# Packing two head-quads per PSUM evacuation in the attention-output path, moving the input normalisation from ScalarE to GpSimd, and trimming the gather matrix

A Trainium2 kernel in raw Bass, reviewed for correctness before it was run.

## The reference

~~~python
import numpy as np
import jax
import jax.numpy as jnp
def _softmax(x, axis=-1):
    return jax.nn.softmax(x, axis=axis)
def _gelu(x):
    return jax.nn.gelu(x, approximate=True)
def _silu(x):
    return jax.nn.silu(x)
def _sigmoid(x):
    return jax.nn.sigmoid(x)
def _layernorm(x, axis=-1, eps=1e-05):
    m = jnp.mean(x, axis=axis, keepdims=True)
    v = jnp.var(x, axis=axis, keepdims=True)
    return (x - m) / jnp.sqrt(v + eps)
def _scatter_add(tgt, idx, src, axis=0):
    return tgt.at[idx].add(src)
def _segment_sum(src, seg, n):
    return jax.ops.segment_sum(src, seg, n)
kernel_name = 'mk_prb_d1_jaxref_r8_989fe9'
def setup_inputs(seed: int=0):
    np.random.seed(seed)
    _w = jnp.asarray
    def _L0_attn_setup():
        import jax, jax.numpy as jnp
        import numpy as np
        H = 16
        TOPK_RATIO = 0.05
        LN_EPS = 1e-05
        def _layernorm(t, gamma, beta):
            mu = t.mean(-1, keepdims=True)
            var = t.var(-1, keepdims=True)
            return (t - mu) * jax.lax.rsqrt(var + LN_EPS) * gamma + beta
        key = jax.random.key(seed)
        ks = jax.random.split(key, 4)
        B, N, C = (2, 256, 128)
        x = jax.random.normal(ks[0], (B, N, C), dtype=jnp.float32)
        Wqkv = jax.random.normal(ks[1], (3 * C, C), dtype=jnp.float32) * (1.0 / np.sqrt(C))
        Wproj = jax.random.normal(ks[2], (C, C), dtype=jnp.float32) * (1.0 / np.sqrt(C))
        return {'x': x, 'Wqkv': Wqkv, 'bqkv': jnp.zeros((3 * C,), jnp.float32), 'q_gamma': jnp.ones((C // H,), jnp.float32), 'q_beta': jnp.zeros((C // H,), jnp.float32), 'k_gamma': jnp.ones((C // H,), jnp.float32), 'k_beta': jnp.zeros((C // H,), jnp.float32), 'alpha': jnp.full((H,), 0.5, jnp.float32), 'Wproj': Wproj, 'bproj': jnp.zeros((C,), jnp.float32)}
    _L0_attn_in = _L0_attn_setup()
    def _L0_ffn_setup():
        import jax, jax.numpy as jnp
        import numpy as np
        NUM_OPS, B, T, D = (8, 8, 64, 128)
        key = jax.random.key(seed)
        k1, k2, k3, k4 = jax.random.split(key, 4)
        x = jax.random.normal(k1, (B, T, D), dtype=jnp.float32)
        W = jax.random.normal(k2, (NUM_OPS, D, D), dtype=jnp.float32) * 0.02
        b = jnp.zeros((NUM_OPS, D), dtype=jnp.float32)
        logits = 0.001 * jax.random.normal(k3, (NUM_OPS,), dtype=jnp.float32)
        u = jax.random.uniform(k4, (NUM_OPS,), dtype=jnp.float32, minval=1e-06, maxval=1.0 - 1e-06)
        return {'x': x, 'W': W, 'b': b, 'logits': logits, 'u': u}
    _L0_ffn_in = _L0_ffn_setup()
    _d = {'L0_attn_x': _L0_attn_in['x'], 'L0_attn_Wqkv': _L0_attn_in['Wqkv'], 'L0_attn_bqkv': _L0_attn_in['bqkv'], 'L0_attn_q_gamma': _L0_attn_in['q_gamma'], 'L0_attn_q_beta': _L0_attn_in['q_beta'], 'L0_attn_k_gamma': _L0_attn_in['k_gamma'], 'L0_attn_k_beta': _L0_attn_in['k_beta'], 'L0_attn_alpha': _L0_attn_in['alpha'], 'L0_attn_Wproj': _L0_attn_in['Wproj'], 'L0_attn_bproj': _L0_attn_in['bproj'], 'L0_ffn_W': _L0_ffn_in['W'], 'L0_ffn_b': _L0_ffn_in['b'], 'L0_ffn_logits': _L0_ffn_in['logits'], 'L0_ffn_u': _L0_ffn_in['u']}
    _x0 = _d['L0_attn_x']
    _d['L0_attn_x'] = jax.random.normal(jax.random.fold_in(jax.random.key(seed), 1), (32, 256, 128), dtype=_x0.dtype)
    del _x0
    return _d
def reference(L0_attn_x, L0_attn_Wqkv, L0_attn_bqkv, L0_attn_q_gamma, L0_attn_q_beta, L0_attn_k_gamma, L0_attn_k_beta, L0_attn_alpha, L0_attn_Wproj, L0_attn_bproj, L0_ffn_W, L0_ffn_b, L0_ffn_logits, L0_ffn_u):
    def _L0_attn_ref(x, Wqkv, bqkv, q_gamma, q_beta, k_gamma, k_beta, alpha, Wproj, bproj):
        import jax, jax.numpy as jnp
        import numpy as np
        H = 16
        TOPK_RATIO = 0.05
        LN_EPS = 1e-05
        def _layernorm(t, gamma, beta):
            mu = t.mean(-1, keepdims=True)
            var = t.var(-1, keepdims=True)
            return (t - mu) * jax.lax.rsqrt(var + LN_EPS) * gamma + beta
        B, N, C = x.shape
        D = C // H
        qkv = (x @ Wqkv.T + bqkv).reshape(B, N, 3, H, D).transpose(2, 0, 3, 1, 4)
        q, k, v = (qkv[0], qkv[1], qkv[2])
        q = _layernorm(q, q_gamma, q_beta)
        k = _layernorm(k, k_gamma, k_beta)
        scores = jnp.einsum('bhnd,bhmd->bhnm', q, k) / jnp.sqrt(jnp.float32(D))
        aw = jax.nn.softmax(scores, axis=-1)
        topk = max(1, int(N * TOPK_RATIO))
        kth = jax.lax.top_k(aw, topk)[0][..., -1:]
        mask = (aw >= kth).astype(aw.dtype)
        aws = aw * mask
        aws = aws / (aws.sum(-1, keepdims=True) + 1e-08)
        o_s = jnp.einsum('bhnm,bhmd->bhnd', aws, v)
        qf = jax.nn.softmax(q, axis=-1)
        kf = jax.nn.softmax(k, axis=-1)
        kv = jnp.einsum('bhnd,bhne->bhde', kf, v)
        z = jnp.einsum('bhnd,bhd->bhn', qf, kf.sum(axis=2))
        o_l = jnp.einsum('bhnd,bhde->bhne', qf, kv) / (z[..., None] + 1e-06)
        a = jax.nn.sigmoid(alpha).reshape(1, H, 1, 1)
        o = (a * o_s + (1.0 - a) * o_l).transpose(0, 2, 1, 3).reshape(B, N, C)
        return o @ Wproj.T + bproj
    def _L0_ffn_ref(x, W, b, logits, u):
        import jax, jax.numpy as jnp
        import numpy as np
        NUM_OPS, B, T, D = (8, 8, 64, 128)
        gumbel = -jnp.log(-jnp.log(u))
        idx = jnp.argmax(jax.nn.log_softmax(logits) + gumbel)
        out = jnp.einsum('btd,de->bte', x, W[idx]) + b[idx]
        return out
    x = L0_attn_x
    xn = _layernorm(x, axis=-1)
    x = x + _L0_attn_ref(xn, L0_attn_Wqkv, L0_attn_bqkv, L0_attn_q_gamma, L0_attn_q_beta, L0_attn_k_gamma, L0_attn_k_beta, L0_attn_alpha, L0_attn_Wproj, L0_attn_bproj) + _L0_ffn_ref(xn, L0_ffn_W, L0_ffn_b, L0_ffn_logits, L0_ffn_u)
    return x
_drawn_inputs = setup_inputs
def setup_inputs(seed=0):
    import zlib
    import numpy as np
    out = dict(_drawn_inputs(seed))
    spreads = {'L0_attn_bqkv': (0.0, 0.1),
     'L0_attn_q_gamma': (1.0, 0.2),
     'L0_attn_q_beta': (0.0, 0.1),
     'L0_attn_k_gamma': (1.0, 0.2),
     'L0_attn_k_beta': (0.0, 0.8),
     'L0_attn_alpha': (0.5, 0.6),
     'L0_attn_bproj': (0.0, 0.1),
     'L0_ffn_b': (0.0, 0.1)}
    factors = {}
    for name, (base, spread) in spreads.items():
        noise = np.random.default_rng([zlib.crc32(name.encode()), seed]).standard_normal(out[name].shape)
        drawn = base * np.exp(spread * noise) if base else spread * noise
        out[name] = jnp.asarray(drawn.astype(out[name].dtype))
    for name, factor in factors.items():
        out[name] = (out[name] * factor).astype(out[name].dtype)
    return out
~~~

## The kernel before

This version passed the check below.

Parts that the change does not touch are left out, as marked.

~~~python
from contextlib import ExitStack
import numpy as np
import concourse.bass as bass
from concourse import mybir
F32 = mybir.dt.float32
BF16 = mybir.dt.bfloat16
ALU = mybir.AluOpType
ACT = mybir.ActivationFunctionType
AX_X = mybir.AxisListType.X
P = 128
H = 16
D = 8
C = H * D
N = 256
NT = N // P
TOPK = max(1, int(N * 0.05))
LN_EPS = 1e-5
SUM_EPS = 1e-8
SHARE_MIN = 1e-20
Z_EPS = 1e-6
SIDE_SCALE = float(np.float32(D) ** -0.25)
UNITS = H // 2
TILES = 4
QUADS = H // 4
VW = 32
VA = D + 1
REMOVED = -1.0
HUGE = float(2 ** 40)
PARTS = 3
SLOTS = [(0, 0), (0, 1), (0, 2), (1, 0), (1, 1), (1, 2), (2, 0), (2, 1)]
SLOTS_OF = ((slice(0, 3), slice(3, 6), slice(6, 8)), (slice(0, 8, 3), slice(1, 8, 3), slice(2, 8, 3)))
ROWS = len(SLOTS) * D
POOL_TILES = (3, 2, 4, 3, 4, 3, 3, 2)
POOL_SUM = sum(POOL_TILES)
POOL_UPTO = tuple(sum(POOL_TILES[:v]) for v in range(UNITS + 1))
RING = 8
FIRST = 4
XRING = 4
STEPS = 5
GROUPS = 2 * NT * H
def wait(engine, semaphore, value):
    if isinstance(value, int) and value <= 0:
        return None
    return engine.wait_ge(semaphore, value)
def wait_alone(engine, semaphore, value, passed):
    w = wait(engine, semaphore, value)
    if w is not None:
        w.then_inc(passed, 1)
def build(nc, x, Wqkv, bqkv, q_gamma, q_beta, k_gamma, k_beta, alpha, Wproj, bproj, W, bW, logits, u, y):
    B = x.shape[0]
    OPS = W.shape[0]
# ... lines 52 to 55 left out
    scratch = nc.dram_tensor("part_slots", (2, H * ROWS, N), BF16, kind="Internal").ap()
    x_t = x.rearrange("b (t p) c -> b p t c", p=P)
    y_t = y.rearrange("b (t p) c -> b p t c", p=P)
    def exists(batch):
        return not isinstance(batch, int) or 0 <= batch < B
    with ExitStack() as ctx:
        def sb(name, shape, dt=F32):
            return ctx.enter_context(nc.sbuf_tensor(name, shape, dt))
        def ps(name, shape, dt=F32):
            return ctx.enter_context(nc.psum_tensor(name, shape, dt))
        def sem(name):
            return ctx.enter_context(nc.semaphore(name))
        ident = sb("ident", [P, P])
        minus_huge = sb("minus_huge", [P, P], BF16)
        minus_one = sb("minus_one", [P, P], BF16)
        gather = sb("gather", [P, P])
        eps_ident = sb("eps_ident", [P, P])
        own_head = sb("own_head", [P, H, VA])
        ones_row = sb("ones_row", [1, P])
        eps_row = sb("eps_row", [1, H, VA])
        w_in = sb("w_in", [P, 4, P])
        w_qk = sb("w_qk", [P, 2 * C])
        w_v = sb("w_v", [P, C])
        w_proj = sb("w_proj", [P, C])
        w_mean = sb("w_mean", [P, 2 * H])
        b_row = sb("b_row", [PARTS, 3 * C])
        b_mean = sb("b_mean", [PARTS, 2 * H])
        b_out = sb("b_out", [PARTS, C])
# ... lines 84 to 130 left out
        sums_rec, lin_rec, k_rec = (over_rec[:, i * NT * H:(i + 1) * NT * H] for i in range(3))
        lin = sb("lin", [P, 2, NT, C])
        x_res = sb("x_res", [P, NT, C])
        top = sb("top", [P, 2, TILES, 9])
        drop = sb("drop", [P, 2, TILES, 9])
        e8 = sb("e8", [P, 2, TILES, 8])
        next8 = sb("next8", [P, RING, TILES, 8])
        rest = sb("rest", [P, TILES, N])
        e = sb("e", [P, RING, TILES, N])
        below = sb("below", [P, RING, TILES, N], BF16)
        kept = sb("kept", [P, 4, 2, NT, N])
        z = sb("z", [P, 2, NT, H])
        oT = sb("oT", [P, 2, QUADS, N])
        o_sparse = sb("o_sparse", [P, NT, C])
        osT = sb("osT", [P, N])
        out_sb = sb("out_sb", [P, NT, C])
        score_ps = ps("score_ps", [P, 2, 2, NT, N])
        turn_ps = ps("turn_ps", [P, 2, NT, N])
        pv_ps = ps("pv_ps", [P, 512])
        work_ps = ps("work_ps", [P, 512])
        names = """wqk_loaded wvp_loaded bq_loaded gb_loaded gate_loaded ops_loaded even_x_loaded odd_x_loaded res_loaded y_stored
            pool_const pool_step gather_ready ident_ready setup_p setup_q gate_step
            wqk_copied w_vpT wvp_copied wqk_ready bqk_ready gb_ready gate_diff gate_logs mix_ready wv_ready bv_ready head_ready bout_ready
            scores_ready top_ready rest_ready next_ready drop_ready e8_ready waits_passed
            exp_done below_pool below_act turn_ready turn_copied pv_ready pv_copied
# ... lines 156 to 168 left out
        def _(sp):
            sp.dma_start(x_sb[:, 0], x_t[0]).then_inc(x_loaded[0], 16)
            sp.dma_start(b_row[:, :], bqkv.partition_broadcast(PARTS)).then_inc(s["bq_loaded"], 16)
            sp.dma_start(mix[:, 0, :], alpha.partition_broadcast(P)).then_inc(s["gate_loaded"], 16)
# ... lines 173 to 175 left out
            sp.dma_start(w_in[:, 3, :], Wproj).then_inc(s["wvp_loaded"], 16)
            sp.dma_start(x_sb[:, 1], x_t[1]).then_inc(x_loaded[1], 16)
            for i, (g_in, b_in) in enumerate(((q_gamma, q_beta), (k_gamma, k_beta))):
                sp.dma_start(gamma_in[:, i, :], g_in.partition_broadcast(P)).then_inc(s["gb_loaded"], 16)
# ... lines 180 to 183 left out
            def store(it):
                if exists(it - 2):
                    wait_alone(sp, s["y_ready"], it - 1, s["waits_passed"])
                    sp.dma_start(y_t[it - 2], out_sb[:]).then_inc(s["y_stored"], 16)
            def body(it, par, xr):
                nxt = 1 - par
                if exists(it + 3) and not (isinstance(it, int) and it < -1):
# ... lines 191 to 195 left out
                if exists(it + 1):
                    wait_alone(sp, s["first_loaded"], 32 * (it + 1), s["waits_passed"])
                    wait_alone(sp, s["slots_loaded"], 32 * (it + 1), s["waits_passed"])
                    for p in range(PARTS):
                        wait_alone(sp, s["part_ready"], PARTS * (it + 1) + p + 1, s["waits_passed"])
                        for side in range(2):
                            slots = SLOTS_OF[side][p]
                            n = len(range(len(SLOTS))[slots])
                            dst = scratch[side].rearrange("(c s) n -> c s n", c=C)[:, slots]
                            sp.dma_start(dst, part[:, p, side, :].unsqueeze(1).to_broadcast([P, n, N])).then_inc(
                                s["slots_written"], 16)
                    wait_alone(sp, s["slots_written"], 16 * 2 * PARTS * (it + 2), s["waits_passed"])
                    wait_alone(sp, s["scores_ready"], UNITS * it, s["waits_passed"])
                    for units, loaded in ((slice(0, FIRST), "first_loaded"), (slice(FIRST, UNITS), "slots_loaded")):
                        for side, dst in enumerate((q_slots, k_slots)):
                            sp.dma_start(dst[:, nxt, units],
                                         scratch[side].rearrange("(g p) n -> p g n", p=P)[:, units]).then_inc(
                                             s[loaded], 16)
                store(it)
# ... lines 215 to 217 left out
        def _(pool):
            def select(out, op, fill, base_, pattern, mult, n):
                pool.wait_ge(s["pool_step"], n)
                return nc.gpsimd.affine_select(out=out, in_=out, compare_op=op, fill=fill, base=base_,
                                               pattern=pattern, channel_multiplier=mult)
            nc.gpsimd.memset(ident[:], 0.0).then_inc(s["pool_step"], 1)
            select(ident[:], ALU.not_equal, 1.0, 0, [[-1, P]], 1, 1).then_inc(s["ident_ready"], 1)
            nc.gpsimd.memset(minus_huge[:], 0.0).then_inc(s["pool_step"], 1)
            nc.gpsimd.memset(own_head[:], 1.0).then_inc(s["pool_step"], 1)
            nc.gpsimd.memset(ones_row[:], 1.0).then_inc(s["pool_const"], 1)
            nc.gpsimd.memset(ones3[:], 1.0).then_inc(s["gather_ready"], 1)
            nc.gpsimd.memset(v_aug[:], 0.0).then_inc(s["pool_step"], 1)
            select(minus_huge[:], ALU.not_equal, -HUGE, 0, [[-1, P]], 1, 4).then_inc(s["pool_const"], 1)
            select(own_head[:], ALU.is_ge, 0.0, 0, [[-D, H], [0, VA]], 1, 4).then_inc(s["pool_step"], 1)
            select(own_head[:], ALU.is_ge, 0.0, D - 1, [[D, H], [0, VA]], -1, 5).then_inc(s["pool_const"], 1)
            for par in range(2):
                nc.gpsimd.memset(v_aug[:, par, :, :, D:VA], 1.0).then_inc(s["pool_const"], 1)
            nc.gpsimd.memset(top[:], 0.0).then_inc(s["pool_const"], 1)
            nc.gpsimd.memset(eps_row[:], 0.0).then_inc(s["pool_step"], 1)
            pool.wait_ge(s["pool_step"], 6)
            nc.gpsimd.memset(eps_row[:, :, D:VA], Z_EPS).then_inc(s["pool_const"], 1)
            nc.gpsimd.memset(gather[:], 0.0).then_inc(s["pool_step"], 1)
            nc.gpsimd.memset(minus_one[:], 0.0).then_inc(s["pool_step"], 1)
            used = gather[:, 0:4 * VA].rearrange("p (j e) -> p j e", e=VA)
            spare = gather[:, 4 * VA:].rearrange("p (j e) -> p j e", e=VW - VA)
            select(used, ALU.not_equal, 1.0, 0, [[-VW, 4], [-1, VA]], 1, 7).then_inc(s["gather_ready"], 1)
            select(spare, ALU.not_equal, 1.0, -VA, [[-VW, 4], [-1, VW - VA]], 1, 7).then_inc(s["gather_ready"], 1)
            select(minus_one[:], ALU.not_equal, -1.0, 0, [[-1, P]], 1, 8).then_inc(s["gather_ready"], 1)
            pool.wait_ge(s["pool_const"], 7)
            gb = gamma[:].rearrange("p a h d -> p (a h d)")
            bb = beta[:].rearrange("p a h d -> p (a h d)")
            def halves(ap):
                return ap.rearrange("p (t f) -> p t f", t=NT)
            def heads(ap):
                return ap.rearrange("p (g d) -> p g d", d=D)
            def spread(ap):
                return ap.unsqueeze(2).to_broadcast([P, NT * 2 * H, D])
            def refine(it):
                lo = 0 if exists(it + 1) else GROUPS
                hi = GROUPS + NT if exists(it + 2) else GROUPS
                n = STEPS * (it + 2)
                v, r, half, out = (rsqrt[:, i, lo:hi] for i in range(4))
                pool.wait_ge(s["rsqrt_ready"], 2 * (it + 3))
                nc.gpsimd.tensor_tensor(half, half, v, ALU.mult).then_inc(s["newton"], 1)
                wait_alone(pool, s["newton"], n + 1, s["waits_passed"])
                nc.gpsimd.tensor_scalar(half, half, -1.0, 1.5, ALU.mult, ALU.add).then_inc(s["newton"], 1)
                pool.wait_ge(s["newton"], n + 2)
                nc.gpsimd.tensor_tensor(out, r, half, ALU.mult).then_inc(s["newton"], 1)
            def shift(it):
                n = STEPS * (it + 2)
                pool.wait_ge(s["newton"], n + 3)
                nc.gpsimd.tensor_tensor(x_shift[:, 0], moments[:, GROUPS:, 0], rsqrt[:, 3, GROUPS:],
                                        ALU.mult).then_inc(s["newton"], 1)
                wait_alone(pool, s["newton"], n + 4, s["waits_passed"])
                nc.gpsimd.tensor_scalar(x_shift[:, 1], x_shift[:, 0], -1.0, None, ALU.mult).then_inc(s["newton"], 1)
            def normalise(it, n):
                if n == 0:
                    pool.wait_ge(s["raw_ready"], it + 2)
                    pool.wait_ge(s["newton"], STEPS * (it + 2) + 3)
                    nc.gpsimd.tensor_tensor(heads(qk_a[:]), heads(qk_raw[:]), spread(rsqrt[:, 3, 0:GROUPS]),
                                            ALU.mult).then_inc(s["n_step"], 1)
                else:
                    pool.wait_ge(s["n_step"], 2 * (it + 1) + n)
                    dst, src, other, op, done = (
                        (qk_b, qk_a, gb, ALU.mult, "n_step"), (qkn, qk_b, bb, ALU.add, "qkn_ready"))[n - 1]
# ... lines 283 to 319 left out
            def body(it, par, xr):
                nxt = 1 - par
                for u_ in range(UNITS):
# ... lines 323 to 325 left out
                    if exists(it):
                        q = u_ % 2
                        wait(pool, s["e8_ready"], g - 1)
                        wait_alone(pool, s["top_ready"], TILES * (g + 1), s["waits_passed"])
                        nc.gpsimd.tensor_tensor(drop[:, q], top[:, q], top[:, q, :, 1:2].to_broadcast(
                            [P, TILES, 9]), ALU.subtract).then_inc(s["drop_ready"], 1)
                    if u_ == 0 and it >= 0 and exists(it + 1):
                        pool.wait_ge(s["sq_ready"], it + 2)
                        src = qk_sq[:].rearrange("p (g d) -> p g d", d=D)
                        for i, (dst, w) in enumerate(((sq_half[:], 4), (sq_quarter[:], 2),
                                                      (moments[:, 0:GROUPS, 1:2], 1))):
                            if i:
                                pool.wait_ge(s["sq_step"], 2 * it + i)
                            nc.gpsimd.tensor_tensor(dst, src[:, :, 0:w], src[:, :, w:2 * w], ALU.add).then_inc(
                                s["sq_step" if i < 2 else "ss_ready"], 1)
                            src = dst
# ... lines 342 to 345 left out
                    if exists(it if u_ >= 2 else it - 1):
                        r = (u_ - 2) % RING
                        for t in range(POOL_TILES[r]):
                            wait_alone(pool, s["next_ready"], TILES * (g - 2) + t + 1, s["waits_passed"])
                            nc.gpsimd.tensor_scalar(below[:, r, t, :], e[:, r, t, :],
                                                    next8[:, r, t, TOPK - 9:TOPK - 8], None,
# ... lines 352 to 356 left out
                    if u_ == 3 and it >= 0 and exists(it + 1):
                        pool.wait_ge(s["dmax_ready"], it + 2)
                        nc.gpsimd.tensor_tensor(heads(d_sub[:]), heads(qkn[:]), spread(d_max[:]),
                                                ALU.subtract).then_inc(s["dsub_ready"], 1)
                    if u_ == 4 and it >= -1 and exists(it + 2):
                        shift(it)
                    if u_ == 0 and exists(it - 1):
                        pool.wait_ge(s["over_ready"], it + 1)
                        nc.gpsimd.tensor_tensor(lin[:, nxt].rearrange("p t (h d) -> p (t h) d", d=D),
                                                lin_raw[:, :, 0:D],
                                                lin_rec.unsqueeze(2).to_broadcast([P, NT * H, D]),
                                                ALU.mult).then_inc(s["lin_ready"], 1)
                    if u_ == 5 and exists(it + 1):
                        pool.wait_ge(s["dexp_ready"], it + 2)
                        src = qk_exp[:, nxt, :, 1, :].rearrange("p t (h d) -> p t h d", d=D)
                        for i, (dst, w) in enumerate(((k_half[:], 4), (k_quarter[:], 2),
                                                      (k_sum.unsqueeze(2), 1))):
                            if i:
                                pool.wait_ge(s["ksum_step"], 2 * (it + 1) + i)
                            dst = dst.rearrange("p (t h) w -> p t h w", t=NT)
                            nc.gpsimd.tensor_tensor(dst, src[:, :, :, 0:w], src[:, :, :, w:2 * w], ALU.add).then_inc(
                                s["ksum_step" if i < 2 else "ksum_ready"], 1)
                            src = dst
                    if u_ == 7 and exists(it + 1):
                        pool.wait_ge(s["over_ready"], it + 2)
                        pool.wait_ge(s["dexp_ready"], it + 2)
                        nc.gpsimd.tensor_tensor(k_feat[:].rearrange("p t (h d) -> p t h d", d=D),
                                                qk_exp[:, nxt, :, 1, :].rearrange("p t (h d) -> p t h d", d=D),
                                                k_rec.rearrange("p (t h) -> p t h", t=NT).unsqueeze(3).to_broadcast(
                                                    [P, NT, H, D]), ALU.mult).then_inc(s["feat_ready"], 1)
                    if u_ == 7 and exists(it - 1):
                        pool.wait_ge(s["over_ready"], it + 2)
                        nc.gpsimd.tensor_tensor(o_sparse[:].rearrange("p t (h d) -> p (t h) d", d=D),
                                                sums_sb[:, :, 0:D],
# ... lines 391 to 394 left out
        def _(dve):
# ... lines 396 to 400 left out
            def in_parts(row, cols):
# ... lines 402 to 411 left out
                return nc.vector.scalar_tensor_tensor(out=bias3[:, cols], in0=r2, scalar=own[2], in1=total,
                                                      op0=ALU.mult, op1=ALU.add)
            def newton(cols, n):
                v, r, half, out = (rsqrt[:, i, cols] for i in range(4))
                dve.wait_ge(s["rsqrt_ready"], 2 * (n // STEPS + 1))
# ... lines 417 to 584 left out
        def _(act):
# ... lines 586 to 624 left out
            def body(it, par, xr):
                nxt = 1 - par
                for u_ in range(UNITS):
# ... lines 628 to 634 left out
                    if u_ == 7 and it >= -1 and (exists(it + 1) or exists(it) or exists(it - 1)):
                        wait(act, s["lin_ready"], it)
                        act.wait_ge(s["over_logs"], it + 2)
                        lo, hi = over_range(it)
                        nc.scalar.activation(over_rec[:, lo:hi], over_log[:, lo:hi], ACT.Exp, scale=-1.0).then_inc(
                            s["over_ready"], 1)
                    if u_ == 1 and exists(it - 2):
                        act.wait_ge(s["w_osT"], it - 1)
                        nc.scalar.copy(osT[:], pv_ps[:, 0:N]).then_inc(s["osT_copied"], 1)
                    if u_ == 1 and (exists(it + 1) or exists(it + 2)):
                        rsqrt_steps(it)
                    if u_ == 3 and exists(it):
                        act.wait_ge(s["w_lin"], it + 1)
                        wait(act, s["lin_ready"], it)
                        nc.scalar.copy(lin_raw.rearrange("p g e -> p (g e)"), work_ps[:, 0:NT * H * VA]).then_inc(
                            s["lin_copied"], 1)
                    if u_ == 4 and exists(it + 1):
                        act.wait_ge(s["w_qkT"], it + 2)
                        wait(act, s["slots_written"], 16 * 2 * PARTS * (it + 1))
                        nc.scalar.copy(part[:, 0], work_ps[:].rearrange("p (a n) -> p a n", a=2)).then_inc(
                            s["part_ready"], 1)
                    if u_ == 6 and exists(it + 1):
# ... lines 657 to 660 left out
                    if exists(it):
                        act.wait_ge(s["drop_ready"], g + 1)
                        if u_ == 0:
                            wait(act, s["w_turn"], it - 1)
                        wait(act, s["turn_ready"], g - RING + 1)
                        for t in range(TILES):
                            nc.scalar.activation(e[:, u_ % RING, t, :], score_ps[:, u_ % 2, t // 2, t % 2, :], ACT.Exp,
                                                 bias=drop[:, u_ % 2, t, 0:1],
                                                 accum_out=z[:, par, t % 2, 2 * u_ + t // 2:2 * u_ + t // 2 + 1]
                                                 ).then_inc(s["exp_done"], 1)
                        nc.scalar.activation(e8[:, u_ % 2], drop[:, u_ % 2, :, 1:9], ACT.Exp).then_inc(s["e8_ready"], 1)
                    if exists(it if u_ >= 2 else it - 1):
                        r = (u_ - 2) % RING
                        act.wait_ge(s["next_ready"], TILES * (g - 1))
                        for t in range(POOL_TILES[r], TILES):
                            nc.scalar.activation(below[:, r, t, :], e[:, r, t, :], ACT.Relu, scale=-1.0,
                                                 bias=next8[:, r, t, TOPK - 9:TOPK - 8]).then_inc(s["below_act"], 1)
                    if u_ % 2 == 0 and exists(it if u_ >= 6 else it - 1):
                        act.wait_ge(s["pv_ready"], it * QUADS + (u_ - 6) // 2 + 1)
                        if u_ == 6:
                            wait(act, s["w_turn"], it - 1)
                        nc.scalar.copy(oT[:, par if u_ >= 6 else nxt, (u_ - 6) // 2 % 4], pv_ps[:, 0:N]).then_inc(
                            s["pv_copied"], 1)
                    if u_ == 5 and exists(it - 1):
                        act.wait_ge(s["w_turn"], it)
                        wait(act, s["osp_ready"], it - 1)
                        nc.scalar.copy(sums_sb.rearrange("p g e -> p (g e)"), pv_ps[:, 0:NT * H * VA]).then_inc(
                            s["sums_copied"], 1)
                    if u_ == 0 and exists(it):
                        act.wait_ge(s["w_qfT"], it + 1)
                        wait(act, s["w_lin"], it)
                        nc.scalar.copy(qfT[:], work_ps[:, 0:N]).then_inc(s["qfT_copied"], 1)
                    if u_ in (4, 5) and exists(it + 1):
                        p = u_ - 3
                        act.wait_ge(s["w_rest"], 2 * (it + 1) + p)
                        nc.scalar.copy(part[:, p], work_ps[:].rearrange("p (a n) -> p a n", a=2)).then_inc(
                            s["part_ready"], 1)
                    if u_ == (5 if it == -1 else 4) and exists(it + 1):
                        act.wait_ge(s["dsub_ready"], it + 2)
                        nc.scalar.activation(qk_exp[:, nxt].rearrange("p t a c -> p (t a c)"), d_sub[:], ACT.Exp,
                                             scale=1.0 / SIDE_SCALE).then_inc(s["dexp_ready"], 1)
                    if u_ == 3 and exists(it - 2):
                        act.wait_ge(s["w_out"], it - 1)
                        wait(act, s["y_stored"], 16 * (it - 2))
                        nc.scalar.copy(out_sb[:], pv_ps[:, 0:NT * C].rearrange("p (t c) -> p t c", t=NT)).then_inc(
                            s["y_ready"], 1)
                    if u_ == 5 and exists(it + 2):
                        act.wait_ge(s["newton"], STEPS * (it + 3))
                        wait(act, s["w_xT"], it + 3)
                        for t in range(NT):
                            nc.scalar.activation(xn[:, t], x_sb[:, par, t], ACT.Identity, scale=rsqrt[:, 3, GROUPS + t:GROUPS + t + 1],
                                                 bias=x_shift[:, 1, t:t + 1]).then_inc(s["xn_ready"], 1)
                    if u_ == 6 and it >= -1 and (exists(it + 1) or exists(it) or exists(it - 1)):
                        if exists(it + 1):
                            act.wait_ge(s["ksum_ready"], it + 2)
                        if exists(it):
                            act.wait_ge(s["lin_copied"], it + 1)
                        if exists(it - 1):
                            act.wait_ge(s["sums_copied"], it)
                        lo, hi = over_range(it)
                        nc.scalar.activation(over_log[:, lo:hi], over[:, lo:hi, D], ACT.Ln).then_inc(
                            s["over_logs"], 1)
                    if u_ == 6 and exists(it + 2):
                        act.wait_ge(s["w_xT"], it + 4)
                        nc.scalar.copy(xnT[:, (xr + 2) % XRING], work_ps[:, 0:N]).then_inc(s["xT_copied"], 1)
                    if u_ == 7 and exists(it + 2):
                        act.wait_ge(s["w_qk_ready"], it + 3)
                        nc.scalar.activation(qk_sq[:], work_ps[:], ACT.Square,
                                             scale=float(D ** -0.5)).then_inc(s["sq_ready"], 1)
                        wait(act, s["n_step"], 2 * (it + 2))
                        nc.scalar.copy(qk_raw[:], work_ps[:]).then_inc(s["raw_ready"], 1)
                    if (it, u_) == (-2, 7):
                        act.wait_ge(s["w_vpT"], 1)
                        nc.scalar.copy(w_v[:], pv_ps[:, 0:C])
                        nc.scalar.copy(w_proj[:], pv_ps[:, C:2 * C]).then_inc(s["wvp_copied"], 1)
            iterations(act, body)
        @block.tensor
        def _(pe):
# ... lines 739 to 741 left out
            for i in range(2):
                last = nc.tensor.transpose(work_ps[:, i * P:(i + 1) * P], w_in[:, i, :], ident[:])
            last.then_inc(s["w_xT"], 1)
            def body(it, par, xr):
                nxt = 1 - par
# ... lines 747 to 760 left out
                def turn(u_):
# ... lines 762 to 764 left out
                    pe.wait_ge(s["below_pool"], POOL_SUM * batch + POOL_UPTO[r + 1])
                    wait(pe, s["below_act"], (UNITS * TILES - POOL_SUM) * batch + TILES * (r + 1) - POOL_UPTO[r + 1])
                    wait(pe, s["turn_copied"], g2)
                    for hh in range(2):
                        for nt in range(NT):
                            t = 2 * hh + nt
                            for mc in range(NT):
                                dst = turn_ps[:, hh, mc, nt * P:(nt + 1) * P]
                                keys = slice(mc * P, (mc + 1) * P)
                                mm(dst, e[:, r, t, keys], ident[:], start=True, stop=False, is_transpose=True)
                                last = mm(dst, below[:, r, t, keys], minus_huge[:], start=False, stop=True)
                    last.then_inc(s["turn_ready"], 1)
                def product(u_):
                    quad = it * QUADS + (u_ - 6) // 2
                    side = par if u_ >= 6 else nxt
                    q = (u_ - 6) // 2 % 4
                    pe.wait_ge(s["turn_copied"], 2 * (quad + 1))
                    wait(pe, s["pv_copied"], quad)
                    if u_ == 6:
                        wait(pe, s["sums_copied"], it)
                    if u_ == 2 and exists(it - 2):
                        pe.wait_ge(s["osT_copied"], it - 1)
                    if u_ == 4 and exists(it - 2):
                        pe.wait_ge(s["y_ready"], it - 1)
                    for mc in range(NT):
                        for j in range(4):
                            v_ = 2 * q + j // 2
                            last = mm(pv_ps[32 * j:32 * (j + 1), 0:N], v_aug[:, side, mc, 4 * q + j, :],
                                      kept[:, v_ % 4, j % 2, mc, :], start=(mc == 0), stop=(mc == NT - 1),
                                      tile_position=(0, 32 * j))
                    last.then_inc(s["pv_ready"], 1)
                def sums():
                    pe.wait_ge(s["pv_copied"], QUADS * it)
                    for t in range(NT):
                        for q in range(QUADS):
                            at = (t * QUADS + q) * 4 * VA
                            mm(pv_ps[:, at:at + 4 * VA], oT[:, nxt, q, t * P:(t + 1) * P], gather[:, 0:4 * VA],
                               start=(t == 0 and q == 0), stop=False, skip_group_check=True)
                    if it == 1:
                        pe.wait_ge(s["eps_ready"], 1)
                    for t in range(NT):
                        over_t = pv_ps[:, t * H * VA:(t + 1) * H * VA].rearrange("p (h e) -> p h e", e=VA)[:, :, D]
                        last = mm(over_t, eps_ident[:], z[:, nxt, t, :], start=False, stop=True, skip_group_check=True)
                    last.then_inc(s["w_turn"], 1)
                def remainder(p):
                    pe.wait_ge(s["part_ready"], PARTS * (it + 1) + p + 1)
                    mm(work_ps[:], minus_one[:], part[:, p].rearrange("p a n -> p (a n)"), start=False,
                       stop=True, skip_group_check=True).then_inc(s["w_rest"], 1)
                def early(u_):
                    if u_ == 0 and exists(it):
                        pe.wait_ge(s["dexp_ready"], it + 1)
                        if exists(it + 1):
                            pe.wait_ge(s["raw_ready"], it + 2)
                        else:
                            pe.wait_ge(s["v_copied"], it + 1)
                        for t in range(NT):
                            last = nc.tensor.transpose(work_ps[:, t * P:(t + 1) * P], qk_exp[:, par, t, 0, :], ident[:])
                        last.then_inc(s["w_qfT"], 1)
                    if u_ == 1 and exists(it - 2):
                        pe.wait_ge(s["osp_ready"], it - 1)
                        pe.wait_ge(s["lin_ready"], it - 1)
                        pe.wait_ge(s["pv_copied"], QUADS * it - 2 if exists(it - 1) else QUADS * B)
                        for t in range(NT):
                            dst = pv_ps[:, t * P:(t + 1) * P]
                            mm(dst, o_sparse[:, t, :], ident[:], start=True, stop=False, is_transpose=True)
                            last = mm(dst, lin[:, par, t, :], ident[:], start=False, stop=True, is_transpose=True)
                        last.then_inc(s["w_osT"], 1)
                    if u_ == 3 and exists(it - 2):
                        pe.wait_ge(s["osT_copied"], it - 1)
                        pe.wait_ge(s["pv_copied"], QUADS * it - 1 if exists(it - 1) else QUADS * B)
                        pe.wait_ge(s["bout_ready"], 1)
                        pe.wait_ge(s["res_loaded"], 16 * (it - 1))
                        for t in range(NT):
                            dst = pv_ps[:, t * C:(t + 1) * C]
                            mm(dst, ident[:], x_res[:, t, :], start=True, stop=False)
                            mm(dst, xnT[:, (xr - 2) % XRING, t * P:(t + 1) * P], w_sel[:], start=False, stop=False)
                            mm(dst, ones3[:], bias3[:, 3 * C:4 * C], start=False, stop=False)
                            last = mm(dst, osT[:, t * P:(t + 1) * P], w_proj[:], start=False, stop=True)
                        last.then_inc(s["w_out"], 1)
                    if u_ == 5 and exists(it + 1):
                        remainder(1)
                    if u_ == 6 and exists(it + 1):
                        if it == -1:
                            pe.wait_ge(s["wv_ready"], 1)
                            pe.wait_ge(s["bv_ready"], 1)
                        pe.wait_ge(s["part_ready"], PARTS * (it + 2))
                        for t in range(NT):
                            dst = work_ps[:, t * C:(t + 1) * C]
                            mm(dst, xnT[:, (xr + 1) % XRING, t * P:(t + 1) * P], w_v[:], start=True, stop=False)
                            last = mm(dst, ones3[:], bias3[:, 2 * C:3 * C], start=False, stop=True)
                        last.then_inc(s["w_v_ready"], 1)
                    if u_ == 7 and exists(it + 2):
                        pe.wait_ge(s["xT_copied"], it + 4)
                        if it == -2:
                            pe.wait_ge(s["wqk_ready"], 1)
                            pe.wait_ge(s["pool_const"], 7)
                            pe.wait_ge(s["gather_ready"], 4)
                        for t in range(NT):
                            dst = work_ps[:, t * 2 * C:(t + 1) * 2 * C]
                            mm(dst, xnT[:, (xr + 2) % XRING, t * P:(t + 1) * P], w_qk[:], start=True, stop=False)
                            if it == -2 and t == 0:
                                pe.wait_ge(s["bqk_ready"], 1)
                            last = mm(dst, ones3[:], bias3[:, 0:2 * C], start=False, stop=True)
                        last.then_inc(s["w_qk_ready"], 1)
                def late(u_):
                    if u_ == 1 and exists(it):
                        pe.wait_ge(s["qfT_copied"], it + 1)
                        pe.wait_ge(s["feat_ready"], it + 1)
                        for t in range(NT):
# ... lines 874 to 884 left out
                    if u_ == 3 and exists(it + 1):
                        wait(pe, s["lin_copied"], it + 1)
                        pe.wait_ge(s["qkn_ready"], it + 2)
                        for side in range(2):
# ... lines 889 to 896 left out
                    if u_ == 6 and exists(it + 2):
                        pe.wait_ge(s["xn_ready"], NT * (it + 3))
                        wait(pe, s["v_copied"], it + 2)
                        wait(pe, s["xT_copied"], it + 3)
                        for t in range(NT):
                            last = nc.tensor.transpose(work_ps[:, t * P:(t + 1) * P], xn[:, t, :], ident[:])
                        last.then_inc(s["w_xT"], 1)
                def other_weights():
                    pe.wait_ge(s["wvp_loaded"], 16 * 2)
# ... lines 906 to 922 left out
_NAMES = ["L0_attn_x", "L0_attn_Wqkv", "L0_attn_bqkv", "L0_attn_q_gamma", "L0_attn_q_beta", "L0_attn_k_gamma",
          "L0_attn_k_beta", "L0_attn_alpha", "L0_attn_Wproj", "L0_attn_bproj", "L0_ffn_W", "L0_ffn_b",
          "L0_ffn_logits", "L0_ffn_u"]
def kernel(**inputs):
# ... lines 927 to 930 left out
    for name in _NAMES:
        a = np.ascontiguousarray(inputs[name])
        arrays[f"in_{name}"] = a
        args.append(nc.dram_tensor(f"in_{name}", a.shape, mybir.dt.from_np(a.dtype), kind="ExternalInput").ap())
    shape = arrays["in_L0_attn_x"].shape
    args.append(nc.dram_tensor("out_y", shape, F32, kind="ExternalOutput").ap())
# ... lines 937 to 940 left out
~~~

## The change

The change lightens ScalarE. Products of two consecutive head-quads land in opposite 256-column halves of `pv_ps`, so one 512-column copy into a reshaped `oT` replaces two 256-column copies, and the counts of `pv_copied` are halved to match. From trip -1 onward GpSimd produces `xn` with a two-scalar `tensor_scalar` right after `shift`, leaving only the first batch on ScalarE. `gather` shrinks to the 36 columns that are read, and one setup select goes away.

~~~diff
--- before.py
+++ after.py
@@ -67,9 +67,9 @@
             return ctx.enter_context(nc.semaphore(name))
         ident = sb("ident", [P, P])
         minus_huge = sb("minus_huge", [P, P], BF16)
         minus_one = sb("minus_one", [P, P], BF16)
-        gather = sb("gather", [P, P])
+        gather = sb("gather", [P, 4 * VA])
         eps_ident = sb("eps_ident", [P, P])
         own_head = sb("own_head", [P, H, VA])
         ones_row = sb("ones_row", [1, P])
         eps_row = sb("eps_row", [1, H, VA])
@@ -139,9 +139,9 @@
         e = sb("e", [P, RING, TILES, N])
         below = sb("below", [P, RING, TILES, N], BF16)
         kept = sb("kept", [P, 4, 2, NT, N])
         z = sb("z", [P, 2, NT, H])
-        oT = sb("oT", [P, 2, QUADS, N])
+        oT = sb("oT", [P, 2, QUADS // 2, 2, N])
         o_sparse = sb("o_sparse", [P, NT, C])
         osT = sb("osT", [P, N])
         out_sb = sb("out_sb", [P, NT, C])
         score_ps = ps("score_ps", [P, 2, 2, NT, N])
@@ -237,12 +237,10 @@
             pool.wait_ge(s["pool_step"], 6)
             nc.gpsimd.memset(eps_row[:, :, D:VA], Z_EPS).then_inc(s["pool_const"], 1)
             nc.gpsimd.memset(gather[:], 0.0).then_inc(s["pool_step"], 1)
             nc.gpsimd.memset(minus_one[:], 0.0).then_inc(s["pool_step"], 1)
-            used = gather[:, 0:4 * VA].rearrange("p (j e) -> p j e", e=VA)
-            spare = gather[:, 4 * VA:].rearrange("p (j e) -> p j e", e=VW - VA)
+            used = gather[:].rearrange("p (j e) -> p j e", e=VA)
             select(used, ALU.not_equal, 1.0, 0, [[-VW, 4], [-1, VA]], 1, 7).then_inc(s["gather_ready"], 1)
-            select(spare, ALU.not_equal, 1.0, -VA, [[-VW, 4], [-1, VW - VA]], 1, 7).then_inc(s["gather_ready"], 1)
             select(minus_one[:], ALU.not_equal, -1.0, 0, [[-1, P]], 1, 8).then_inc(s["gather_ready"], 1)
             pool.wait_ge(s["pool_const"], 7)
             gb = gamma[:].rearrange("p a h d -> p (a h d)")
             bb = beta[:].rearrange("p a h d -> p (a h d)")
@@ -365,8 +363,14 @@
                         nc.gpsimd.tensor_tensor(lin[:, nxt].rearrange("p t (h d) -> p (t h) d", d=D),
                                                 lin_raw[:, :, 0:D],
                                                 lin_rec.unsqueeze(2).to_broadcast([P, NT * H, D]),
                                                 ALU.mult).then_inc(s["lin_ready"], 1)
+                    if u_ == 4 and it >= -1 and exists(it + 2):
+                        pool.wait_ge(s["newton"], STEPS * (it + 3))
+                        wait(pool, s["w_xT"], it + 3)
+                        for t in range(NT):
+                            nc.gpsimd.tensor_scalar(xn[:, t], x_sb[:, par, t], rsqrt[:, 3, GROUPS + t:GROUPS + t + 1],
+                                                    x_shift[:, 1, t:t + 1], ALU.mult, ALU.add).then_inc(s["xn_ready"], 1)
                     if u_ == 5 and exists(it + 1):
                         pool.wait_ge(s["dexp_ready"], it + 2)
                         src = qk_exp[:, nxt, :, 1, :].rearrange("p t (h d) -> p t h d", d=D)
                         for i, (dst, w) in enumerate(((k_half[:], 4), (k_quarter[:], 2),
@@ -674,13 +678,13 @@
                         act.wait_ge(s["next_ready"], TILES * (g - 1))
                         for t in range(POOL_TILES[r], TILES):
                             nc.scalar.activation(below[:, r, t, :], e[:, r, t, :], ACT.Relu, scale=-1.0,
                                                  bias=next8[:, r, t, TOPK - 9:TOPK - 8]).then_inc(s["below_act"], 1)
-                    if u_ % 2 == 0 and exists(it if u_ >= 6 else it - 1):
+                    if u_ in (0, 4) and exists(it - 1):
                         act.wait_ge(s["pv_ready"], it * QUADS + (u_ - 6) // 2 + 1)
-                        if u_ == 6:
-                            wait(act, s["w_turn"], it - 1)
-                        nc.scalar.copy(oT[:, par if u_ >= 6 else nxt, (u_ - 6) // 2 % 4], pv_ps[:, 0:N]).then_inc(
+                        if u_ == 0:
+                            wait(act, s["w_turn"], it - 2)
+                        nc.scalar.copy(oT[:, nxt, u_ // 4].rearrange("p a n -> p (a n)"), pv_ps[:]).then_inc(
                             s["pv_copied"], 1)
                     if u_ == 5 and exists(it - 1):
                         act.wait_ge(s["w_turn"], it)
                         wait(act, s["osp_ready"], it - 1)
@@ -703,11 +707,11 @@
                         act.wait_ge(s["w_out"], it - 1)
                         wait(act, s["y_stored"], 16 * (it - 2))
                         nc.scalar.copy(out_sb[:], pv_ps[:, 0:NT * C].rearrange("p (t c) -> p t c", t=NT)).then_inc(
                             s["y_ready"], 1)
-                    if u_ == 5 and exists(it + 2):
-                        act.wait_ge(s["newton"], STEPS * (it + 3))
-                        wait(act, s["w_xT"], it + 3)
+                    if u_ == 5 and it == -2:
+                        act.wait_ge(s["newton"], STEPS)
+                        act.wait_ge(s["w_xT"], 1)
                         for t in range(NT):
                             nc.scalar.activation(xn[:, t], x_sb[:, par, t], ACT.Identity, scale=rsqrt[:, 3, GROUPS + t:GROUPS + t + 1],
                                                  bias=x_shift[:, 1, t:t + 1]).then_inc(s["xn_ready"], 1)
                     if u_ == 6 and it >= -1 and (exists(it + 1) or exists(it) or exists(it - 1)):
@@ -777,10 +781,11 @@
                 def product(u_):
                     quad = it * QUADS + (u_ - 6) // 2
                     side = par if u_ >= 6 else nxt
                     q = (u_ - 6) // 2 % 4
+                    half = 1 - q % 2
                     pe.wait_ge(s["turn_copied"], 2 * (quad + 1))
-                    wait(pe, s["pv_copied"], quad)
+                    wait(pe, s["pv_copied"], quad // 2)
                     if u_ == 6:
                         wait(pe, s["sums_copied"], it)
                     if u_ == 2 and exists(it - 2):
                         pe.wait_ge(s["osT_copied"], it - 1)
@@ -788,18 +793,18 @@
                         pe.wait_ge(s["y_ready"], it - 1)
                     for mc in range(NT):
                         for j in range(4):
                             v_ = 2 * q + j // 2
-                            last = mm(pv_ps[32 * j:32 * (j + 1), 0:N], v_aug[:, side, mc, 4 * q + j, :],
+                            last = mm(pv_ps[32 * j:32 * (j + 1), half * N:(half + 1) * N], v_aug[:, side, mc, 4 * q + j, :],
                                       kept[:, v_ % 4, j % 2, mc, :], start=(mc == 0), stop=(mc == NT - 1),
                                       tile_position=(0, 32 * j))
                     last.then_inc(s["pv_ready"], 1)
                 def sums():
-                    pe.wait_ge(s["pv_copied"], QUADS * it)
+                    pe.wait_ge(s["pv_copied"], QUADS // 2 * it)
                     for t in range(NT):
                         for q in range(QUADS):
                             at = (t * QUADS + q) * 4 * VA
-                            mm(pv_ps[:, at:at + 4 * VA], oT[:, nxt, q, t * P:(t + 1) * P], gather[:, 0:4 * VA],
+                            mm(pv_ps[:, at:at + 4 * VA], oT[:, nxt, q // 2, 1 - q % 2, t * P:(t + 1) * P], gather[:],
                                start=(t == 0 and q == 0), stop=False, skip_group_check=True)
                     if it == 1:
                         pe.wait_ge(s["eps_ready"], 1)
                     for t in range(NT):
@@ -822,17 +827,16 @@
                         last.then_inc(s["w_qfT"], 1)
                     if u_ == 1 and exists(it - 2):
                         pe.wait_ge(s["osp_ready"], it - 1)
                         pe.wait_ge(s["lin_ready"], it - 1)
-                        pe.wait_ge(s["pv_copied"], QUADS * it - 2 if exists(it - 1) else QUADS * B)
+                        pe.wait_ge(s["pv_copied"], QUADS // 2 * it - 1 if exists(it - 1) else QUADS // 2 * B)
                         for t in range(NT):
                             dst = pv_ps[:, t * P:(t + 1) * P]
                             mm(dst, o_sparse[:, t, :], ident[:], start=True, stop=False, is_transpose=True)
                             last = mm(dst, lin[:, par, t, :], ident[:], start=False, stop=True, is_transpose=True)
                         last.then_inc(s["w_osT"], 1)
                     if u_ == 3 and exists(it - 2):
                         pe.wait_ge(s["osT_copied"], it - 1)
-                        pe.wait_ge(s["pv_copied"], QUADS * it - 1 if exists(it - 1) else QUADS * B)
                         pe.wait_ge(s["bout_ready"], 1)
                         pe.wait_ge(s["res_loaded"], 16 * (it - 1))
                         for t in range(NT):
                             dst = pv_ps[:, t * C:(t + 1) * C]
@@ -857,9 +861,9 @@
                         pe.wait_ge(s["xT_copied"], it + 4)
                         if it == -2:
                             pe.wait_ge(s["wqk_ready"], 1)
                             pe.wait_ge(s["pool_const"], 7)
-                            pe.wait_ge(s["gather_ready"], 4)
+                            pe.wait_ge(s["gather_ready"], 3)
                         for t in range(NT):
                             dst = work_ps[:, t * 2 * C:(t + 1) * 2 * C]
                             mm(dst, xnT[:, (xr + 2) % XRING, t * P:(t + 1) * P], w_qk[:], start=True, stop=False)
                             if it == -2 and t == 0:
~~~

## The check

The check is the build for the chip, then a run in the instruction-level simulator with its race detector on. The run must end, and the outputs must be finite and agree with the reference within bounds. The ways it can end:

A. it passes
B. a data race: two accesses to the same memory (SBUF, PSUM or DRAM) that nothing orders, a PSUM bank conflict among them
C. a semaphore race: a wait that different increments can meet, or an increment or clear that is not ordered with a wait and can change what the wait sees
D. deadlock or hang: instructions wait on each other for ever, whether the build finds the cycle, the simulator stops, or the run times out
E. NaN or inf turns up in an output or on the way
F. wrong values: finite, but they differ from the reference by more than the check allows
G. a read of memory that was never written or still holds another tile's data, or an access out of bounds
H. the build refuses the kernel: no space, an operand or instruction that the hardware rules do not allow, or a check of the builder such as low-precision accumulation
I. the chip stops the program with an error

## The review, before the run

**`pv_ps`, halves.** `half = 1 - q % 2` sends q=0 (u_ 6) to columns 256:512, q=1 (next trip, u_ 0) to 0:256, q=2 (u_ 2) to 256:512 and q=3 (u_ 4) to 0:256. The copies run at u_ 0 and u_ 4, after `pv_ready` reaches 4it-2 and 4it, which are the right quad counts. All 512 columns and 128 partitions have been written by then. `oT[:, nxt, q // 2, 1 - q % 2, ...]` in `sums` matches that layout.

**Other tenants between a product and its copy.**
- Between u_ 6 and u_ 0 nothing else in the steady loop uses the bank.
- Between u_ 2 and u_ 4, `w_out` writes 0:256 while q=2 waits in 256:512. Its `start=True` clears written bits over the bank. The Trainium skill's PSUM page says bits are cleared, not data, and q=2's group is already closed. The old code already did this between t=0 and t=1 of `w_out`.
- `sums` reaches column 288, inside the second half, but waits for `QUADS // 2 * it`, the u_ 4 copy.

**Bank conflicts, PE write against ACT read.** This bank now holds live data in both halves, so every pair matters:
- u_ 0 copy against u_ 1 transposes: `pv_copied` ≥ 2it-1. When `exists(it - 2)` is false, the u_ 2 product waits for the same value.
- `osT` copy against the u_ 2 product and `w_out`: `osT_copied` ≥ it-1.
- `out_sb` copy against the u_ 4 product: `y_ready` ≥ it-1.
- u_ 4 copy against `sums`: 2it.
- Sums copy against the u_ 6 product: `sums_copied` ≥ it.
- The quad behind the wait deleted from `w_out` now lies in columns it does not write; its u_ 4 copy follows `w_out` through `y_ready` and the u_ 4 product, and the u_ 0 copy is awaited at u_ 1. In the drain trip B+1, the u_ 1 wait for 2B precedes it.

**`quad // 2`.** For quads 4it-3, 4it-2, 4it-1 and 4it it gives 2it-2, 2it-1, 2it-1 and 2it. Two copies per batch make these exactly the copies needed. Every changed PE wait is equal to or weaker than before, so these waits add no new cycle.

**`oT` reuse.** The copy at trip it overwrites what `sums` read at trip it-2. `wait(act, s["w_turn"], it - 2)` is the correct count.

**`xn` on GpSimd.**
- `refine` adds 3 and `shift` adds 2, so `STEPS * (it + 3)` covers the write of `x_shift[:, 1]`.
- `w_xT` is 1 after setup and reaches it+4 in trip it, so it+3 frees `xn`.
- `xn_ready` is incremented by ACT at trip -2 and by GpSimd afterwards. GpSimd's first increment follows `w_xT` ≥ 2, which follows PE's wait for 2, so no wait can be met by the wrong increment.
- Reuse of `x_shift` and rsqrt row 3 is ordered through `xn_ready`, the transposes, `w_qk_ready` and `sq_ready`, which GpSimd awaits at u_ 0 of the next trip.
- ACT no longer waits on `newton` for `xn` in steady state. Its next `rsqrt_steps` consumes sums that GpSimd makes after `refine`, and that handoff should order the reuse.
- PE's `xn_ready` wait no longer implies that ACT left `work_ps`. `part_ready` ≥ PARTS*(it+2) and `v_copied` ≥ it+2 cover that explicitly.

**Operands.** Both scalars are fp32 `[P, 1]`, everything is in SBUF, and mult then add with -mean·rsqrt is the same affine. Two roundings instead of a fused one is negligible, apart from rare near-ties in the top-k.

**`gather`.** The `used` view spans 36 columns exactly. Memsets 7 and 8 of `pool_step` keep their numbers. `gather_ready` now gets ones3, gather and minus_one, which is 3, and PE waits for 3.

**Least trust.** `wait(pe, s["pv_copied"], quad // 2)` divides a value that may be a run-time loop expression; if floor division is not lowered there, the build fails. Next come omitted waiters: the writer of `kept` should use `pv_ready`, and an omitted wait on the old `pv_copied` scale would hang. The SP reload of `x_sb` should follow `xn_ready` or a later signal. Nothing visible contradicts any of these.

Chances: A 0.75, B 0.06, C 0.02, D 0.06, E 0.01, F 0.03, G 0.01, H 0.05, I 0.01

Forecast: A

## The result

The version passed the check.

## An earlier try

An earlier version of this change failed with a data race:

~~~text
PsumBankConflict: PSUM bank conflict (core 0): PE WRITE(pv_ps) and the earlier Activation READ(pv_ps) both use PSUM bank 6, partitions 0-31, and nothing orders them: the earlier instruction is Activation instruction #183 and engine PE is only synchronized with Activation instructions through #182. Two engines may not access one 2048-byte PSUM bank within the same 32-partition quadrant at the same time, reads included and whether or not their bytes overlap (here partitions 0-127 on Activation and 0-31 on PE): the bank is one single-ported RAM per partition and the hardware does not arbitrate. On trn2 the NEFF runs to completion and NRT reports TRAINIUM_NC_ERROR_TYPE_PSUM_COLLISION (NRT_EXEC_COMPLETED_WITH_ERR, code 1004), a colliding read can return corrupted data and a colliding Activation or DVE write is mostly dropped; measured for every pairing of a PE write, an Activation read or write and a DVE read or write in one block, clean across quadrants and across banks. Order the two with a semaphore wait, or put them on different banks. (neuron-cc's scheduler fences such pairs, in a pass concourse does not run; Tile serializes the accesses to each PSUM bank.)
[cut]
~~~

From that version to this one:

~~~diff
--- before.py
+++ after.py
@@ -781,18 +781,20 @@
                 def product(u_):
                     quad = it * QUADS + (u_ - 6) // 2
                     side = par if u_ >= 6 else nxt
                     q = (u_ - 6) // 2 % 4
                     half = 1 - q % 2
                     pe.wait_ge(s["turn_copied"], 2 * (quad + 1))
                     wait(pe, s["pv_copied"], quad // 2)
                     if u_ == 6:
                         wait(pe, s["sums_copied"], it)
+                    if u_ == 2 and exists(it - 2):
+                        pe.wait_ge(s["osT_copied"], it - 1)
                     if u_ == 4 and exists(it - 2):
                         pe.wait_ge(s["y_ready"], it - 1)
                     for mc in range(NT):
                         for j in range(4):
                             v_ = 2 * q + j // 2
                             last = mm(pv_ps[32 * j:32 * (j + 1), half * N:(half + 1) * N], v_aug[:, side, mc, 4 * q + j, :],
                                       kept[:, v_ % 4, j % 2, mc, :], start=(mc == 0), stop=(mc == NT - 1),
                                       tile_position=(0, 32 * j))
                     last.then_inc(s["pv_ready"], 1)
~~~

## Which parts matter

Each of these was run through the same check:

- the change without its part at lines 241 to 369 (from `used = gather[:, 0:4 * VA].rearrange("p (j e) -> p j e", e=VA)`) of the kernel before: was refused by the build ("AssertionError: TensorScalarAffineSelect input 1 (gather) has a count below 1 in its access pattern [[36, 128], [0, 0], [0, 23]] ([step, count] per dimension): it is an empty slice. Skip the instruction when the slice is empty (on trn2 a count of 0 can hang the engine's next instruction) /   line 937, in kernel: build(nc, *args) /   line 217, in build: @block.gpsimd")
- the change without its part at lines 678 to 709 (from `if u_ % 2 == 0 and exists(it if u_ >= 6 else it - 1):`) of the kernel before: was refused by the build ("AssertionError: tensor_copy free size mismatch: AP[0] has 512 elements per partition, AP[1] has 256 elements per partition /   line 588, in build: @block.scalar /   line 740, in _: iterations(act, body)")
- the change without its part at lines 826 to 861 (from `pe.wait_ge(s["pv_copied"], QUADS * it - 2 if exists(it - 1) else QUADS`) of the kernel before: deadlocked ("DeadlockException: Deadlock detected! / simulate(): machine quiescent with 42 timeline(s) still parked — deadlock: /   core 0 I-12402: parked on SemWait { wait: SyncWait { sync_type: semaphore, id: 152, ant_name: Some("w_qk_ready"), wait_mode: sem_ge_imm, wait_value: Some(1), wait_reg: None }, receive_overhead_ns: 8 }")

## Why

**The shared bank, `pv_ps`.** The two halves are different columns of one bank, so using the other half gives no protection between engines. The earlier try shows this. It lacked the wait on `osT_copied` in `product`, and it failed with `PsumBankConflict` between a PE write on partitions 0-31 and an Activation read on partitions 0-127.

Of the PE writers of `pv_ps` shown, only `product` writes 32 partitions at a time. At u_ 2 it writes columns 256:512, while the `osT` copy reads `pv_ps[:, 0:N]`. The bytes are disjoint, and the tool says that does not matter.

`wait(pe, s["pv_copied"], quad // 2)` cannot stand in for that wait. At u_ 2, quad is 4it-2, so it waits for 2it-1, the copy at u_ 0. ScalarE does the `osT` copy after that one, at u_ 1. The restored line `pe.wait_ge(s["osT_copied"], it - 1)` closes the gap.

**Which half holds which quad.** `half = 1 - q % 2` puts q=2 in 256:512. `w_out` writes 0:256 at u_ 3, while q=2 still waits for its copy at u_ 4. Between engines the columns alone would not do: the u_ 4 copy also waits for the u_ 4 product, which waits for `y_ready` and so follows `w_out`, and the u_ 0 copy is already awaited at u_ 1. Together these are why the old `pv_copied` wait ahead of `w_out` could go. With `half = q % 2`, `w_out` would overwrite q=2 before it is copied (not run). `sums` follows the same layout with `oT[:, nxt, q // 2, 1 - q % 2, ...]`.

**Counts of `pv_copied`.** Each batch now makes two increments, at u_ 0 and u_ 4. The product waits at u_ 0, 2, 4 and 6 become 2it-2, 2it-1, 2it-1 and 2it. The transposes at u_ 1 wait for 2it-1, and `sums` for 2it. Had u_ 1 kept `QUADS * it - 2`, trip 2 would ask for 6 when only 3 copies can have been made (not run alone).

**Reuse of `oT`.** The copy at trip it replaces what `sums` read at trip it-2. `wait(act, s["w_turn"], it - 2)` is that count.

**`gather_ready`.** Dropping one select leaves three increments, and PE now waits for 3. In the run without the last part PE keeps `pe.wait_ge(s["gather_ready"], 4)`. On PE that wait stands before the matmuls that end in `last.then_inc(s["w_qk_ready"], 1)`. The deadlock report shows a timeline parked on `w_qk_ready` at 1, the value that ScalarE's u_ 7 wait has in trip -2. So the waiter on `w_qk_ready` waits for PE, and PE waits for a fourth increment that does not exist.

**`xn` on GpSimd.** `STEPS * (it + 3)` includes both increments of `shift`, so `x_shift[:, 1]` is ready. `w_xT` at it+3 says the previous `xn` has been transposed. ScalarE adds two to `xn_ready` in trip -2 and GpSimd two per trip after, which meets `NT * (it + 3)`.

The move also takes away an implied order: `xn_ready` no longer says that ScalarE has finished reading `work_ps`. `pe.wait_ge(s["part_ready"], PARTS * (it + 2))` and the wait on `v_copied` supply it.

**Not settled.** Two of the runs with a part left out fail in the build, so they show only that shapes must change together. The last one bundles the `gather_ready` and `pv_copied` edits, and the former explains the report. No run isolates the `xn` move. The writer of `kept` and the reload of `x_sb` are in lines not printed; the pass covers them.

## On a chip

The pass shows order and values but not speed: no timing is shown for the lighter ScalarE or for the added `tensor_scalar` on GpSimd, which by the Trainium skill's GPSIMD page shares its SBUF interfaces with VectorE. A top-k choice between near-equal scores could also differ on silicon; nothing shown tests that.

## The review in hindsight

The forecast was right. The step that decided it was listing ScalarE's steady-state reads of `pv_ps` against the PE writes that follow them, by bank and not by column; the setup copies of trip -2 were not listed. The line "`osT` copy against the u_ 2 product and `w_out`: `osT_copied` ≥ it-1." names exactly the pair on which the earlier try failed. The review also saw that the quad behind the deleted wait now lies in columns that `w_out` does not write, and counted `gather_ready` as 3, the count whose old value deadlocks.

One step was thinner than the rest. For ScalarE's reuse of the `rsqrt` rows it says "that handoff should order the reuse" without working out numbers. For row 3 and `x_shift` a firmer argument was partly in print: in the GpSimd code shown, GpSimd both writes and reads them after trip -2 (the calls of `refine`, and those of VectorE's `newton`, which also names row 3, are not printed). Against ScalarE's reads in trip -2, `pool.wait_ge(s["rsqrt_ready"], 2 * (it + 3))` stands ahead of GpSimd's write of row 3 in `refine`, provided that ScalarE raises that semaphore in `rsqrt_steps`, whose body is not printed.

The least-trust item, floor division of a run-time expression, did not materialise.

## What to carry to other kernels

When two results are packed into one PSUM bank to save an evacuation, recheck every pair of engines on that bank by bank and quadrant: disjoint columns need the same waits as overlapping ones. When increments are merged or dropped, recompute every wait on that semaphore, one-off setup waits included, since a stale larger count can deadlock. When a tile is narrowed or reshaped, change every view and copy of it in the same edit; the build refused both mismatches here, but it may accept a stale view that still fits.
